# A change to a kernel

A Trainium2 kernel in raw Bass. Each change is traced through the code before it is run; then its result is given, and at the end why.

## The inputs

The reference program's inputs, by name, type and shape:

~~~text
x: float32 [2, 1024, 256]
ctx_1024: float32 [2, 77, 256]
g_xattn: float32 [1]
g_ffn: float32 [1]
L0_xattn_Wq: float32 [256, 256]
L0_xattn_bq: float32 [256]
L0_xattn_Wk: float32 [256, 256]
L0_xattn_bk: float32 [256]
L0_xattn_Wv: float32 [256, 256]
L0_xattn_bv: float32 [256]
L0_ffn_gamma: float32 [256]
L0_ffn_beta: float32 [256]
L0_ffn_router_w: float32 [8, 256]
L0_ffn_W1: float32 [8, 256, 1024]
L0_ffn_W2: float32 [8, 1024, 256]
~~~

## The kernel

This version passes the check below.

~~~python
from contextlib import ExitStack
import concourse.bass as bass
from concourse import mybir
ALU = mybir.AluOpType
ACT = mybir.ActivationFunctionType
AX = mybir.AxisListType
F32, F16, BF16, I32 = mybir.dt.float32, mybir.dt.float16, mybir.dt.bfloat16, mybir.dt.int32
P = 128
B, S, D = 2, 1024, 256
C = 77
KD = D // P
NT = B * S // P
G = 4
NG = NT // G
E, H = 8, 1024
HC = H // P
TOP = 2
PAIRS = TOP * NT
TILES = (TOP * B * S + E * (P - 1)) // P
EPS = 1e-5
TEMP = 1.5
BETA = 1.0 / D ** 0.5
FILL = [[], [1, 2], [3, 4], [5, 6], [7, 8]]
LATE_UPPER = [[9, 10, 11], [], [12], [13], [14], [15]]
LATE_LOWER = [[9, 10], [11], [12], [13], [14], [15]]
W_SCALE, X_SCALE, H_SCALE = 64.0, 16.0, 16.0
CHUNK = KD * H
NW = 2 * E
NSTAGE = 3
PEELED = len(LATE_LOWER)
WARM = [20, 8, 20, 10]
UNUSED = TOP * B * S
SURE = 37
def gated_attention_moe(nc, x, ctx, g_x, g_f, wq, bq, wk, bk, wv, bv, gamma, beta, router, w1, w2, out):
    with ExitStack() as stack:
        def sb(name, shape, dt=F32):
            return stack.enter_context(nc.sbuf_tensor(name, shape, dt))
        def sem(name):
            return stack.enter_context(nc.semaphore(name))
        u_rows = nc.dram_tensor("u_rows", [B * S, D], F32, kind="Internal").ap()
        z_rows = nc.dram_tensor("z_rows", [B * S + P, D], F32, kind="Internal").ap()
        w_rows = nc.dram_tensor("w_rows", [UNUSED + P, 1], F32, kind="Internal").ap()
        ps = stack.enter_context(nc.psum_tensor("ps", [P, 8, 512], F32))
        w_hi = sb("w_hi", [P, NW * CHUNK], F16)
        w_lo = sb("w_lo", [P, NW * CHUNK], F16)
        stage = sb("stage", [P, NSTAGE, CHUNK])
        xs = sb("xs", [P, NT, D])
        arena = sb("arena", [P, 7168])
        def view(start, cols, dt=F32):
            return arena[:, start:start + cols].bitcast(dt) if dt != F32 else arena[:, start:start + cols]
        xT = view(1024, KD * 512).rearrange("p (k t) -> p k t", k=KD)
        uT = view(2048, KD * 512).rearrange("p (k t) -> p k t", k=KD)
        ub = view(3072, 2 * G * D).rearrange("p (n i d) -> p n i d", n=2, i=G)
        pr = view(5120, 2 * G * C).rearrange("p (n i c) -> p n i c", n=2, i=G)
        pT = view(5760, 512)
        late_hi = w_hi[:, (NW - 2) * CHUNK:].bitcast(F32)
        late_lo = w_lo[:, (NW - 2) * CHUNK:].bitcast(F32)
        wq_sb = late_lo[:, 0:512].rearrange("p (k n) -> p k n", k=KD)
        wk_sb = late_lo[:, 512:1024].rearrange("p (k n) -> p k n", k=KD)
        wv_sb = late_lo[:, 1024:1536].rearrange("p (k n) -> p k n", k=KD)
        wqT = late_lo[:, 1536:2048].rearrange("p (m d) -> p m d", m=KD)
        ctx_sb = late_hi[:, 0:512].rearrange("p (b d) -> p b d", b=B)
        xn = [ap.rearrange("p (i d) -> p i d", i=G) for ap in (view(0, G * D), late_lo[:, 0:G * D])]
        rows = late_hi[:, 512:768]
        ctxT = late_hi[:, 768:768 + KD * B * C].rearrange("p (k c) -> p k c", k=KD)
        kT = late_hi[:, 1088:1088 + KD * B * C].rearrange("p (k c) -> p k c", k=KD)
        at_tile = view(0, PAIRS * TILES // 2, BF16).rearrange("p (k t a) -> p k t a", k=TOP, t=NT)
        coded = view(640, PAIRS * 2 * TILES // 2, BF16).rearrange("p (k t c a) -> p k t c a", k=TOP, t=NT, c=2)
        at_lane = view(1920, PAIRS * P // 2, BF16).rearrange("p (n b) -> p n b", n=PAIRS)
        tot = view(3968, E * NT).rearrange("p (e t) -> p e t", e=E)
        cum = view(4096, E * NT).rearrange("p (e t) -> p e t", e=E)
        pos = view(4224, NT * E).rearrange("p (t e) -> p t e", e=E)
        picked = view(4352, PAIRS * E).rearrange("p (k t e) -> p k t e", k=TOP, t=NT)
        ecmp = view(4608, TILES * E)[0:1].rearrange("p (a e) -> p a e", a=TILES)
        slot = view(4920, 3 * PAIRS).rearrange("p (n c) -> p n c", n=3)
        slot_i = view(5016, 3 * PAIRS, I32).rearrange("p (n c) -> p n c", n=3)
        code = view(5112, 2 * TILES).rearrange("p (n c) -> p n c", n=2)
        dstf = view(5190, 2 * TILES).rearrange("p (n c) -> p n c", n=2)
        slot_i2 = view(5308, TILES, I32)
        etab_f = view(5268, TILES)[0:1]
        ug = view(0, 3 * D).rearrange("p (s d) -> p s d", s=3)
        xf = view(768, D).rearrange("p (k t) -> p k t", k=KD)
        xh = view(1024, 3 * D // 2, F16).rearrange("p (s k t) -> p s k t", s=3, k=KD)
        xl = view(1408, 3 * D // 2, F16).rearrange("p (s k t) -> p s k t", s=3, k=KD)
        hs = view(1792, H)
        hh = view(2816, H // 2, F16)
        hl = view(3328, H // 2, F16)
        ys = view(3840, 3 * D).rearrange("p (s d) -> p s d", s=3)
        ident = sb("ident", [P, P])
        before = sb("before", [P, P], BF16)
        ones_b = sb("ones_b", [P, P], BF16)
        ones_f = sb("ones_f", [P, P])
        lane_no = sb("lane_no", [P, P], BF16)
        tile_no = sb("tile_no", [P, TILES])
        choice_lane = sb("choice_lane", [P, TOP])
        expert_no = sb("expert_no", [P, G, E])
        ttile_no = sb("ttile_no", [P, NT])
        unused_row = sb("unused_row", [P, TILES])
        expo = sb("expo", [P, G])
        vectors = sb("vectors", [P, D + 2 + B * C + E])
        bv_sb, g_sb = vectors[:, 0:D], vectors[:, D:D + 2]
        s_bias = vectors[:, D + 2:D + 2 + B * C]
        r_bias = vectors[:, D + 2 + B * C:]
        tg = sb("tg", [P, 2])
        cols = sb("cols", [P, KD, 12])
        v_sb = sb("v_sb", [P, B * D])
        gk = sb("gk", [P, KD, B * C])
        rg = sb("rg", [P, KD, E])
        gb16 = sb("gb16", [P, KD, 2])
        stats = sb("stats", [P, G, 6])
        mv = sb("mv", [P, 2, 2, G, 2])
        var1 = sb("var1", [P, 2, G])
        rstd1 = sb("rstd1", [P, 2, G])
        var2 = sb("var2", [P, 2, NG, G])
        rstd2 = sb("rstd2", [P, 2, NG, G])
        less_mean = sb("less_mean", [P, NG, G])
        u_bias = sb("u_bias", [P, NG, G])
        res_scale = sb("res_scale", [P, 3, NG, G])
        small = sb("small", [P, 4, G])
        lg = sb("lg", [P, G, E])
        top = sb("top", [P, NT, E])
        top_no = sb("top_no", [P, NT, E], mybir.dt.uint32)
        sel = sb("sel", [P, TOP, NT, E])
        sel_sum = sb("sel_sum", [P, NT * E], BF16)
        edge = sb("edge", [P, E + 1])
        ecnt = sb("ecnt", [P, 4, E])
        ecnt_i = sb("ecnt_i", [P, 2, E], I32)
        pair = sb("pair", [P, TILES], I32)
        src = sb("src", [P, TILES], I32)
        dst = sb("dst", [P, TILES], I32)
        slot_w = sb("slot_w", [P, 3])
        etab = sb("etab", [1, TILES + 1], I32)
        smx = sb("smx", [P, 2, NT])
        wts = sb("wts", [P, TOP, NT])
        x_in = [sem(f"x_in{g}") for g in range(NG)]
        rows_in, wq_in, wk_in, wv_in, vectors_in = (sem(n) for n in ("rows_in", "wq_in", "wk_in", "wv_in", "vectors_in"))
        w_in = [sem(f"w_in{n}") for n in range(NSTAGE)]
        const_made, const_chain = sem("const_made"), sem("const_chain")
        w_hi_made, w_lo_made = sem("w_hi_made"), sem("w_lo_made")
        setup_pe, setup_copied, vectors_made = sem("setup_pe"), sem("setup_copied"), sem("vectors_made")
        ident_made, gates_made = sem("ident_made"), sem("gates_made")
        stats1, pow1, xn_made = sem("stats1"), sem("pow1"), sem("xn_made")
        x_turned, xT_made = sem("x_turned"), sem("xT_made")
        scored, centred, exped = sem("scored"), sem("centred"), sem("exped")
        p_turned, pT_made, attended = sem("p_turned"), sem("pT_made"), sem("attended")
        x2_made, stats2, pow_chain, pow2, pow3, u_made = (sem(n) for n in ("x2_made", "stats2", "pow_chain", "pow2", "pow3", "u_made"))
        warm_made, res_coded = sem("warm_made"), sem("res_coded")
        u_written = [sem(f"u_written{g}") for g in range(NG)]
        u_turned, uT_made = sem("u_turned"), sem("uT_made")
        logits_done, logits_read, ranked = sem("logits_done"), sem("logits_read"), sem("ranked")
        counted, coded_made, coded_out, index_made = (sem(n) for n in ("counted", "coded_made", "coded_out", "index_made"))
        res_made = sem("res_made")
        w_centred, w_exped = sem("w_centred"), sem("w_exped")
        at_tile_made, lanes_made, etab_made, codes_made = (
            sem(n) for n in ("at_tile_made", "lanes_made", "etab_made", "codes_made"))
        dve_step = sem("dve_step")
        gathered = [sem(f"gathered{s}") for s in range(3)]
        scattered = [sem(f"scattered{s}") for s in range(3)]
        uT_ready, xf_made, xh_made, x_ready = sem("uT_ready"), sem("xf_made"), sem("xh_made"), sem("x_ready")
        h_ready, silu_done, hT_ready = sem("h_ready"), sem("silu_done"), sem("hT_ready")
        hh_made, split_done = sem("hh_made"), sem("split_done")
        y_ready, y_out = sem("y_ready"), sem("y_out")
        z_written, weights_made, w_written, dst_made, all_added, out_written = (
            sem(n) for n in ("z_written", "weights_made", "w_written", "dst_made", "all_added", "out_written"))
        weighed = [sem(f"weighed{s}") for s in range(3)]
        N_ROWS, N_VECTORS = 6, 3
        N_CONST = 10
        x_view = x.rearrange("b (p i) d -> b p i d", p=P)
        u_view = u_rows.rearrange("(p t) d -> p t d", p=P)
        def group(ap, g):
            return ap[g // 2, :, G * (g % 2):G * (g % 2) + G, :]
        def weight_source(n):
            e = n // 2
            if n % 2 == 0:
                return w1[e].rearrange("(k p) n -> p k n", p=P)
            return w2[e].rearrange("(c p) n -> p c n", p=P)
        def run_tiles(eng, engine, step, finish):
            for j in range(PEELED):
                step(j, j % 3, j // 3)
            turns = (SURE - PEELED) // 3
            with eng.Fori(0, turns) as i:
                for t in range(3):
                    step(i * 3 + (PEELED + t), t, i + PEELED // 3)
            for j in range(PEELED + 3 * turns, SURE):
                step(j, j % 3, j // 3)
            eng.wait_ge(etab_made, 1)
            with eng.If(tiles_used(engine) > SURE):
                for j in range(SURE, TILES):
                    step(j, j % 3, j // 3)
                finish(TILES)
            with eng.Else():
                finish(SURE)
        def tiles_used(engine):
            return nc.values_load(etab[0:1, TILES:TILES + 1], engines=(engine,), min_val=0, max_val=TILES,
                                  skip_runtime_bounds_check_because="a count of tiles, which the shapes bound")
        def late(which, j):
            return which[j] if isinstance(j, int) and j < PEELED else []
        block = stack.enter_context(nc.Block())
        @block.sync
        def _(sp):
            def load_x(g):
                sp.dma_start(xs[:, G * g:G * g + G, :], group(x_view, g)).then_inc(x_in[g], 16)
            load_x(0)
            for w_sb, w, landed in ((wk_sb, wk, wk_in), (wq_sb, wq, wq_in), (wv_sb, wv, wv_in)):
                sp.dma_start(w_sb, w.rearrange("(k p) n -> p k n", p=P)).then_inc(landed, 16)
            load_x(1)
            for g in range(2, NG):
                load_x(g)
            for n in range(NW):
                if n >= NSTAGE:
                    sp.wait_ge(w_hi_made, n - NSTAGE + 1)
                    sp.wait_ge(w_lo_made, n - NSTAGE + 1)
                shape = "p (k n) -> p k n"
                sp.dma_start(stage[:, n % NSTAGE].rearrange(shape, k=KD if n % 2 == 0 else HC),
                             weight_source(n)).then_inc(w_in[n % NSTAGE], 16)
            sp.wait_ge(all_added, 1)
            for b in range(B):
                sp.dma_start(out[b].rearrange("(p i) d -> p i d", p=P),
                             z_rows[0:B * S].rearrange("(p b i) d -> b p i d", p=P, b=B)[b]).then_inc(out_written, 16)
            sp.wait_ge(out_written, 16 * B)
        @block.gpsimd
        def _(pool):
            pool.memset(ident[:], 0.0).then_inc(const_chain, 1)
            pool.wait_ge(const_chain, 1)
            pool.affine_select(out=ident[:], in_=ident[:], compare_op=ALU.not_equal, fill=1.0, base=0,
                               pattern=[[-1, P]], channel_multiplier=1).then_inc(ident_made, 1)
            pool.memset(vectors[:], 0.0).then_inc(vectors_made, 1)
            pool.memset(ones_b[:], 1.0).then_inc(warm_made, 1)
            pool.wait_ge(vectors_made, 1)
            pool.dma_start(bv_sb[0:1], bv.unsqueeze(0)).then_inc(vectors_in, 16)
            pool.dma_start(g_sb[0:1, 0:1], g_x.unsqueeze(0)).then_inc(vectors_in, 16)
            pool.dma_start(g_sb[0:1, 1:2], g_f.unsqueeze(0)).then_inc(vectors_in, 16)
            pool.memset(expo[:], -0.5).then_inc(const_made, 1)
            pool.memset(ones_f[:], 1.0).then_inc(const_made, 1)
            pool.wait_ge(const_made, 1)
            def power_x(g):
                pool.wait_ge(stats1, g + 1)
                pool.tensor_tensor(rstd1[:, g % 2], var1[:, g % 2], expo[:], ALU.pow).then_inc(pow1, 1)
            def power_x2(g):
                pool.wait_ge(stats2, g + 1)
                pool.tensor_tensor(rstd2[:, 0, g], var2[:, 0, g], expo[:], ALU.pow).then_inc(pow_chain, 1)
                pool.wait_ge(pow_chain, g + 1)
                pool.tensor_tensor(u_bias[:, g], less_mean[:, g], rstd2[:, 0, g], ALU.mult).then_inc(pow2, 1)
                pool.tensor_tensor(rstd2[:, 1, g], var2[:, 1, g], expo[:], ALU.pow).then_inc(pow3, 1)
            power_x(0)
            power_x(1)
            pool.memset(edge[:, 0:1], 0.0).then_inc(const_made, 1)
            pool.memset(before[:], 1.0).then_inc(const_chain, 1)
            pool.wait_ge(const_chain, 2)
            pool.affine_select(out=before[:], in_=before[:], compare_op=ALU.is_gt, fill=0.0, base=0,
                               pattern=[[1, P]], channel_multiplier=-1).then_inc(const_made, 1)
            def numbers(ap, pattern, base, channel):
                pool.iota(ap, pattern=pattern, base=base, channel_multiplier=channel,
                          allow_small_or_imprecise_dtypes=True).then_inc(const_made, 1)
            numbers(lane_no[:], [[1, P]], 0, 0)
            numbers(tile_no[:], [[1, TILES]], 0, 0)
            numbers(choice_lane[:], [[P, TOP]], 1, 1)
            numbers(ttile_no[:], [[1, NT]], 0, 0)
            numbers(expert_no[:], [[0, G], [1, E]], 0, 0)
            numbers(unused_row[:], [[0, TILES]], UNUSED + NT, 1)
            for t in range(NG):
                if t + 2 < NG:
                    power_x(t + 2)
                power_x2(t)
            for k in range(TOP):
                pool.wait_ge(at_tile_made, k + 1)
                pool.tensor_tensor(coded[:, k, :, 1], at_tile[:, k],
                                   ttile_no[:].unsqueeze(2).to_broadcast([P, NT, TILES]), ALU.mult).then_inc(codes_made, 1)
            def gather(j):
                col = min(j, TILES - 1)
                pool.indirect_dma_start(out=ug[:, j % 3], out_offset=None, in_=u_rows,
                                        in_offset=bass.IndirectOffsetOnAxis(ap=src[:, col:col + 1], axis=0)
                                        ).then_inc(gathered[j % 3], 16)
            for g in range(NG):
                pool.wait_ge(u_written[g], 16)
            pool.wait_ge(index_made, 1)
            for j in range(3):
                gather(j)
            def weigh(j):
                pool.indirect_dma_start(out=slot_w[:, j % 3:j % 3 + 1], out_offset=None, in_=w_rows,
                                        in_offset=bass.IndirectOffsetOnAxis(ap=pair[:, j:j + 1], axis=0)
                                        ).then_inc(weighed[j % 3], 16)
            pool.wait_ge(w_written, 32)
            for j in range(3):
                weigh(j)
            pool.wait_ge(z_written, 32)
            pool.wait_ge(dst_made, 1)
            def add_rows(j):
                pool.wait_ge(y_out, j + 1)
                if j > 0:
                    pool.wait_ge(scattered[(j - 1) % 3], 16 * ((j - 1) // 3 + 1))
                pool.indirect_dma_start(out=z_rows, out_offset=bass.IndirectOffsetOnAxis(ap=dst[:, j:j + 1], axis=0),
                                        in_=ys[:, j % 3], in_offset=None, compute_op=ALU.add).then_inc(scattered[j % 3], 16)
            for j in range(SURE):
                if j + 3 < TILES:
                    pool.wait_ge(uT_ready, j + 1)
                    gather(j + 3)
                add_rows(j)
                if j + 3 < TILES:
                    weigh(j + 3)
            pool.wait_ge(etab_made, 1)
            with pool.If(tiles_used(mybir.EngineType.Pool) > SURE):
                pool.wait_ge(uT_ready, TILES - 2)
                gather(TILES)
                for j in range(SURE, TILES):
                    add_rows(j)
                pool.wait_ge(scattered[(TILES - 1) % 3], 16 * ((TILES - 1) // 3 + 1))
            with pool.Else():
                pool.wait_ge(scattered[(SURE - 1) % 3], 16 * ((SURE - 1) // 3 + 1))
                for j in range(SURE, TILES):
                    pool.wait_ge(gathered[j % 3], 16 * (j // 3 + 1))
                    pool.wait_ge(weighed[j % 3], 16 * (j // 3 + 1))
            pool.memset(edge[:, E:E + 1], 0.0).then_inc(all_added, 1)
        @block.scalar
        def _(act):
            def upper(n):
                act.wait_ge(w_in[n % NSTAGE], 16 * (n // NSTAGE + 1))
                act.activation(w_hi[:, n * CHUNK:(n + 1) * CHUNK], stage[:, n % NSTAGE], ACT.Copy,
                               scale=W_SCALE).then_inc(w_hi_made, 1)
            def copy(to, of):
                act.activation(to, of, ACT.Copy).then_inc(setup_copied, 1)
            def turned_x(g):
                act.wait_ge(x_turned, g + 1)
                for k in range(KD):
                    act.activation(xT[:, k], ps[:, k], ACT.Copy).then_inc(xT_made, 1)
            def load_rows(to, of):
                act.dma_start(to, of).then_inc(rows_in, 16)
            load_rows(ctx_sb[0:C], ctx.rearrange("b c d -> c b d"))
            load_rows(rows[0:1], bq.unsqueeze(0))
            load_rows(rows[1:2], bk.unsqueeze(0))
            load_rows(rows[2:3], gamma.unsqueeze(0))
            load_rows(rows[3:4], beta.unsqueeze(0))
            load_rows(rows[4:12], router)
            act.wait_ge(setup_pe, 1)
            copy(cols[:].rearrange("p k n -> p (k n)"), ps[:, 7, 0:24])
            copy(ctxT, ps[:, 6, 0:KD * B * C].rearrange("p (k c) -> p k c", k=KD))
            act.wait_ge(setup_pe, 2)
            copy(wqT, ps[:, 4].rearrange("p (m d) -> p m d", m=KD))
            act.wait_ge(setup_pe, 3)
            act.wait_ge(setup_copied, 1)
            for m in range(KD):
                act.activation(kT[:, m], ps[:, 5, m * B * C:(m + 1) * B * C], ACT.Identity,
                               bias=cols[:, m, 1:2]).then_inc(setup_copied, 1)
            turned_x(0)
            act.wait_ge(setup_pe, 4)
            copy(gk[:], ps[:, 4, 0:KD * B * C].rearrange("p (k c) -> p k c", k=KD))
            act.wait_ge(vectors_made, 1)
            copy(s_bias[0:1], ps[0:1, 7, 32:32 + B * C])
            copy(r_bias[0:1], ps[0:1, 7, 200:208])
            for k in range(KD):
                act.activation(rg[:, k], cols[:, k, 4:12], ACT.Copy, scale=cols[:, k, 2:3]).then_inc(setup_copied, 1)
            act.activation(gb16[:], cols[:, :, 2:4], ACT.Copy, scale=X_SCALE).then_inc(setup_copied, 1)
            act.wait_ge(setup_pe, 5)
            copy(v_sb[0:C], ps[0:C, 3])
            act.activation(tg[:], ps[:, 5, 400:402], ACT.Tanh).then_inc(gates_made, 1)
            def norm_u(g):
                act.wait_ge(pow2, g + 1)
                if g >= 2:
                    act.wait_ge(u_written[g - 2], 16)
                for i in range(G):
                    ins = act.activation(ub[:, g % 2, i], xs[:, G * g + i], ACT.Identity, bias=u_bias[:, g, i:i + 1],
                                         scale=rstd2[:, 0, g, i:i + 1])
                ins.then_inc(u_made, 1)
            def turned_u(g):
                act.wait_ge(u_made, g + 1)
                act.dma_start(u_view[:, G * g:G * g + G, :], ub[:, g % 2]).then_inc(u_written[g], 16)
                act.wait_ge(u_turned, g + 1)
                for k in range(KD):
                    act.activation(uT[:, k], ps[:, 6 + k], ACT.Copy).then_inc(uT_made, 1)
            for t in range(NG):
                for n in FILL[t]:
                    upper(n)
                if t >= 1:
                    norm_u(t - 1)
                act.wait_ge(centred, t + 1)
                act.activation(pr[:, t % 2], pr[:, t % 2], ACT.Exp, scale=BETA).then_inc(exped, 1)
                if t >= 1:
                    turned_u(t - 1)
                act.wait_ge(p_turned, t + 1)
                act.activation(pT[0:C], ps[0:C, 3], ACT.Copy).then_inc(pT_made, 1)
                if t + 1 < NG:
                    turned_x(t + 1)
            for n in FILL[NG]:
                upper(n)
            norm_u(NG - 1)
            turned_u(NG - 1)
            act.wait_ge(res_coded, 1)
            for t in range(NT):
                act.activation(xs[:, t], xs[:, t], ACT.Identity, bias=res_scale[:, 2, t // G, t % G:t % G + 1],
                               scale=res_scale[:, 1, t // G, t % G:t % G + 1]).then_inc(res_made, 1)
            act.wait_ge(res_made, NT)
            act.dma_start(z_rows[0:B * S].rearrange("(p t) d -> p t d", p=P), xs[:]).then_inc(z_written, 16)
            act.dma_start(z_rows[B * S:B * S + P], xs[:, 0]).then_inc(z_written, 16)
            for k in range(TOP):
                act.wait_ge(at_tile_made, k + 1)
                act.activation(coded[:, k, :, 0], at_tile[:, k], ACT.Copy, scale=choice_lane[:, k:k + 1]).then_inc(lanes_made, 1)
            act.wait_ge(w_centred, 1)
            act.activation(top[:], top[:], ACT.Exp, scale=1.0 / TEMP).then_inc(w_exped, 1)
            def upper_hidden(j):
                for half in range(2):
                    part = slice(512 * half, 512 * half + 512)
                    act.wait_ge(hT_ready, j * 2 + (half + 1))
                    act.activation(hh[:, part], ps[:, 2 + half], ACT.Copy, scale=H_SCALE).then_inc(hh_made, 1)
            def step(j, s, turn):
                if not isinstance(j, int) or j > 0:
                    upper_hidden(j - 1)
                for half in range(2):
                    act.wait_ge(h_ready, j * 2 + (half + 1))
                    act.activation(hs[:, 512 * half:512 * half + 512], ps[:, half], ACT.Silu,
                                   scale=1.0 / (W_SCALE * X_SCALE)).then_inc(silu_done, 1)
                for n in late(LATE_UPPER, j + 1):
                    upper(n)
            act.activation(small[:, 0, 0:1], edge[:, 0:1], ACT.Silu)
            act.wait_ge(weights_made, 1)
            act.dma_start(w_rows[0:UNUSED].rearrange("(k p t) o -> p k (t o)", k=TOP, p=P), wts[:]).then_inc(w_written, 16)
            act.dma_start(w_rows[UNUSED:UNUSED + P], edge[:, 0:1]).then_inc(w_written, 16)
            for n in late(LATE_UPPER, 0):
                upper(n)
            def finish(n):
                upper_hidden(n - 1)
            run_tiles(act, mybir.EngineType.Activation, step, finish)
        @block.vector
        def _(dve):
            steps = [0]
            def link(ins):
                steps[0] += 1
                ins.then_inc(dve_step, 1)
                dve.wait_ge(dve_step, steps[0])
            def lower(n):
                dve.wait_ge(w_hi_made, n + 1)
                dve.scalar_tensor_tensor(out=w_lo[:, n * CHUNK:(n + 1) * CHUNK], in0=stage[:, n % NSTAGE],
                                         scalar=W_SCALE, in1=w_hi[:, n * CHUNK:(n + 1) * CHUNK],
                                         op0=ALU.mult, op1=ALU.subtract).then_inc(w_lo_made, 1)
            def moments(g, which):
                for i in range(G):
                    ins = dve.bn_stats(stats[:, i], xs[:, G * g + i])
                link(ins)
                for i in range(G):
                    ins = dve.bn_aggr(mv[:, which, g % 2, i], stats[:, i])
                link(ins)
            def variance_x(g):
                dve.wait_ge(x_in[g], 16)
                moments(g, 0)
                dve.tensor_scalar(var1[:, g % 2], mv[:, 0, g % 2, :, 1], EPS, None, ALU.add).then_inc(stats1, 1)
            def norm_x(g):
                if g == 1:
                    dve.wait_ge(setup_pe, 3)
                if g >= 2:
                    dve.wait_ge(x_turned, g - 1)
                dve.wait_ge(pow1, g + 1)
                for i in range(G):
                    ins = dve.tensor_scalar(xn[g % 2][:, i], xs[:, G * g + i], mv[:, 0, g % 2, i, 0:1],
                                            rstd1[:, g % 2, i:i + 1], ALU.subtract, ALU.mult)
                ins.then_inc(xn_made, 1)
            def centre(g):
                dve.wait_ge(scored, g + 1)
                scores = ps[:, 2, 0:G * C].rearrange("p (i c) -> p i c", i=G)
                link(dve.tensor_reduce(small[:, 0], scores, AX.X, ALU.max))
                dve.tensor_tensor(pr[:, g % 2], scores, small[:, 0].unsqueeze(2).to_broadcast([P, G, C]),
                                  ALU.subtract).then_inc(centred, 1)
            def attend(g):
                dve.wait_ge(exped, g + 1)
                link(dve.tensor_reduce(small[:, 1], pr[:, g % 2], AX.X, ALU.add))
                link(dve.reciprocal(small[:, 2], small[:, 1]))
                if g == 0:
                    dve.wait_ge(gates_made, 1)
                link(dve.tensor_scalar(small[:, 3], small[:, 2], tg[:, 0:1], None, ALU.mult))
                dve.wait_ge(attended, g + 1)
                for i in range(G):
                    row = xs[:, G * g + i]
                    ins = dve.scalar_tensor_tensor(out=row, in0=ps[:, 4 + i // 2, D * (i % 2):D * (i % 2) + D],
                                                   scalar=small[:, 3, i:i + 1], in1=row, op0=ALU.mult, op1=ALU.add)
                ins.then_inc(x2_made, 1)
                dve.wait_ge(x2_made, g + 1)
                moments(g, 1)
                mean, var = mv[:, 1, g % 2, :, 0], mv[:, 1, g % 2, :, 1]
                dve.tensor_scalar(var2[:, 0, g], var, 1.0 + EPS, EPS * EPS, ALU.mult, ALU.add)
                dve.tensor_scalar(less_mean[:, g], mean, -1.0, None, ALU.mult)
                dve.tensor_scalar(var2[:, 1, g], var, EPS, None, ALU.add).then_inc(stats2, 1)
            def choose(g):
                own = slice(G * g, G * g + G)
                dve.wait_ge(logits_done, g + 1)
                dve.tensor_copy(lg[:], ps[:, 3, 0:G * E].rearrange("p (i e) -> p i e", i=G)).then_inc(logits_read, 1)
                dve.wait_ge(logits_read, g + 1)
                for i in range(G):
                    ins = dve.max(top[:, G * g + i], lg[:, i])
                link(ins)
                for i in range(G):
                    ins = dve.max_index(top_no[:, G * g + i], top[:, G * g + i], lg[:, i])
                link(ins)
                for k in range(TOP):
                    ins = dve.tensor_tensor(sel[:, k, own], expert_no[:],
                                            top_no[:, own, k:k + 1].to_broadcast([P, G, E]), ALU.is_equal)
                link(ins)
                dve.tensor_tensor(sel_sum[:, G * E * g:G * E * (g + 1)].rearrange("p (i e) -> p i e", i=G),
                                  sel[:, 0, own], sel[:, 1, own], ALU.add).then_inc(ranked, 1)
            variance_x(0)
            variance_x(1)
            norm_x(0)
            norm_x(1)
            dve.wait_ge(w_in[0], 16)
            dve.tensor_scalar(w_hi[:, 0:CHUNK], stage[:, 0], W_SCALE, None, ALU.mult).then_inc(w_hi_made, 1)
            lower(0)
            for t in range(NG):
                centre(t)
                if t + 2 < NG:
                    variance_x(t + 2)
                for n in FILL[t]:
                    lower(n)
                if t + 2 < NG:
                    norm_x(t + 2)
                attend(t)
                if t == 1:
                    dve.wait_ge(const_made, N_CONST)
                if t >= 1:
                    choose(t - 1)
            dve.wait_ge(pow3, NG)
            link(dve.tensor_scalar(res_scale[:, 0], rstd2[:, 1], tg[:, 1:2], None, ALU.mult))
            dve.tensor_scalar(res_scale[:, 1], res_scale[:, 0], 1.0, None, ALU.add)
            dve.tensor_tensor(res_scale[:, 2], res_scale[:, 0], less_mean[:], ALU.mult).then_inc(res_coded, 1)
            for n in FILL[NG]:
                lower(n)
            choose(NG - 1)
            for g in (NG - 2, NG - 1):
                dve.wait_ge(u_written[g], 16)
            dve.wait_ge(counted, 1)
            link(dve.tensor_copy(tot, ps[:, 7, NT * E:2 * NT * E].rearrange("p (t e) -> p e t", e=E)))
            flat = "p e t -> p (e t)"
            link(dve.tensor_tensor_scan(cum.rearrange(flat), ones_f[:], tot.rearrange(flat), 0.0, ALU.mult, ALU.add))
            link(dve.tensor_copy(edge[:, 1:E + 1], cum[:, :, NT - 1]))
            link(dve.tensor_tensor(ecnt[:, 0], edge[:, 1:E + 1], edge[:, 0:E], ALU.subtract))
            link(dve.tensor_scalar(ecnt_i[:, 0], ecnt[:, 0], float(P - 1), None, ALU.add))
            link(dve.tensor_scalar(ecnt_i[:, 1], ecnt_i[:, 0], 7, None, ALU.arith_shift_right))
            link(dve.tensor_scalar(ecnt[:, 1], ecnt_i[:, 1], 1.0, None, ALU.max))
            link(dve.tensor_tensor_scan(ecnt[:, 2], ones_f[:, 0:E], ecnt[:, 1], 0.0, ALU.mult, ALU.add))
            link(dve.tensor_tensor(ecnt[:, 3], ecnt[:, 2], ecnt[:, 1], ALU.subtract))
            link(dve.scalar_tensor_tensor(out=ecnt[:, 3], in0=ecnt[:, 3], scalar=float(P), in1=edge[:, 0:E],
                                          op0=ALU.mult, op1=ALU.subtract))
            link(dve.tensor_tensor(cum, cum, tot, ALU.subtract))
            link(dve.tensor_tensor(cum, cum, ecnt[:, 3].unsqueeze(2).to_broadcast([P, E, NT]), ALU.add))
            link(dve.tensor_tensor(pos, ps[:, 7, 0:NT * E].rearrange("p (t e) -> p t e", e=E),
                                   cum.rearrange("p e t -> p t e"), ALU.add))
            for k in range(TOP):
                ins = dve.tensor_tensor(picked[:, k], sel[:, k], pos, ALU.mult)
            link(ins)
            link(dve.tensor_reduce(slot[:, 0], picked.rearrange("p k t e -> p (k t) e"), AX.X, ALU.add))
            link(dve.tensor_copy(slot_i[:, 0], slot[:, 0]))
            dve.tensor_scalar(slot_i[:, 1], slot_i[:, 0], 7, None, ALU.arith_shift_right)
            link(dve.tensor_scalar(slot_i[:, 2], slot_i[:, 0], P - 1, None, ALU.bitwise_and))
            link(dve.tensor_copy(slot[:, 1:3], slot_i[:, 1:3]))
            tile_of = slot[:, 1].rearrange("p (k t) -> p k t", k=TOP)
            for k in range(TOP):
                ins = dve.tensor_tensor(at_tile[:, k], tile_no[:].unsqueeze(1).to_broadcast([P, NT, TILES]),
                                        tile_of[:, k].unsqueeze(2).to_broadcast([P, NT, TILES]), ALU.is_equal)
                ins.then_inc(at_tile_made, 1)
            for n in range(PAIRS):
                ins = dve.tensor_scalar(at_lane[:, n], lane_no[:], slot[:, 2, n:n + 1], None, ALU.is_equal)
                if n % 8 == 7:
                    ins.then_inc(coded_made, 1)
            dve.wait_ge(coded_out, 1)
            link(dve.tensor_copy(code.rearrange("p c a -> p (c a)"), ps[:, 7, 256:256 + 2 * TILES]))
            dve.scalar_tensor_tensor(out=dstf[:, 0], in0=code[:, 0], scalar=0.0, in1=unused_row[:], op0=ALU.is_equal, op1=ALU.mult)
            link(dve.scalar_tensor_tensor(out=dstf[:, 1], in0=code[:, 0], scalar=float(NT), in1=code[:, 1],
                                          op0=ALU.mult, op1=ALU.add))
            link(dve.scalar_tensor_tensor(out=pair[:], in0=dstf[:, 1], scalar=float(-NT), in1=dstf[:, 0],
                                          op0=ALU.add, op1=ALU.add))
            dve.tensor_scalar(src[:], pair[:], B * S - 1, None, ALU.bitwise_and).then_inc(index_made, 1)
            link(dve.tensor_scalar(slot_i2, pair[:], 12, 11, ALU.arith_shift_right, ALU.arith_shift_left))
            dve.wait_ge(index_made, 1)
            dve.tensor_tensor(dst[:], src[:], slot_i2, ALU.add).then_inc(dst_made, 1)
            dve.tensor_tensor(ecmp, tile_no[0:1].unsqueeze(2).to_broadcast([1, TILES, E]),
                              ecnt[0:1, 2].unsqueeze(1).to_broadcast([1, TILES, E]), ALU.is_ge).then_inc(dve_step, 1)
            steps[0] += 1
            dve.wait_ge(dve_step, steps[0])
            link(dve.tensor_reduce(etab_f, ecmp, AX.X, ALU.add))
            dve.tensor_copy(etab[:, TILES:TILES + 1], ecnt[0:1, 2, E - 1:E])
            dve.tensor_scalar(etab[:, 0:TILES], etab_f, float(E - 1), float(2 * CHUNK), ALU.min, ALU.mult).then_inc(etab_made, 1)
            link(dve.tensor_copy(smx[:, 0], top[:, :, 0]))
            dve.tensor_tensor(top[:], top[:], smx[:, 0].unsqueeze(2).to_broadcast([P, NT, E]), ALU.subtract).then_inc(w_centred, 1)
            dve.wait_ge(w_exped, 1)
            link(dve.tensor_reduce(smx[:, 1], top[:], AX.X, ALU.add))
            link(dve.reciprocal(smx[:, 0], smx[:, 1]))
            link(dve.tensor_scalar(smx[:, 1], smx[:, 0], tg[:, 1:2], 1.0 / (W_SCALE * H_SCALE), ALU.mult, ALU.mult))
            for k in range(TOP):
                ins = dve.tensor_tensor(wts[:, k], top[:, :, k], smx[:, 1], ALU.mult)
            ins.then_inc(weights_made, 1)
            def prepare(j, s):
                dve.wait_ge(uT_ready, j + 1)
                for k in range(KD):
                    ins = dve.tensor_scalar(xf[:, k], ps[:, 6, k * P:(k + 1) * P], gb16[:, k, 0:1], gb16[:, k, 1:2],
                                            ALU.mult, ALU.add)
                ins.then_inc(xf_made, 1)
                dve.wait_ge(xf_made, j + 1)
                dve.tensor_copy(xh[:, s], xf).then_inc(xh_made, 1)
                dve.wait_ge(xh_made, j + 1)
                dve.tensor_tensor(xl[:, s], xf, xh[:, s], ALU.subtract).then_inc(x_ready, 1)
            def evacuate(j, s, turn):
                dve.wait_ge(y_ready, j + 1)
                if not isinstance(turn, int) or turn > 0:
                    dve.wait_ge(scattered[s], turn * 16)
                dve.wait_ge(weighed[s], turn * 16 + 16)
                dve.tensor_scalar(ys[:, s], ps[:, 7, 0:D], slot_w[:, s:s + 1], None, ALU.mult).then_inc(y_out, 1)
            def lower_hidden(j):
                for half in range(2):
                    part = slice(512 * half, 512 * half + 512)
                    dve.wait_ge(hh_made, j * 2 + (half + 1))
                    dve.scalar_tensor_tensor(out=hl[:, part], in0=ps[:, 2 + half], scalar=H_SCALE, in1=hh[:, part],
                                             op0=ALU.mult, op1=ALU.subtract).then_inc(split_done, 1)
            def step(j, s, turn):
                if not isinstance(j, int) or j > 1:
                    evacuate(j - 2, (s + 1) % 3, turn - (s < 2))
                if not isinstance(j, int) or j > 0:
                    lower_hidden(j - 1)
                prepare(j + 1, (s + 1) % 3)
                for n in late(LATE_LOWER, j):
                    lower(n)
            prepare(0, 0)
            def finish(n):
                evacuate(n - 2, (n - 2) % 3, (n - 2) // 3)
                lower_hidden(n - 1)
                evacuate(n - 1, (n - 1) % 3, (n - 1) // 3)
            run_tiles(dve, mybir.EngineType.DVE, step, finish)
        @block.tensor
        def _(pe):
            def keep_warm(times, bank):
                for _ in range(times):
                    pe.matmul(ps[:, bank].rearrange("p (n q) -> p n q", n=4), ones_b[:],
                              ones_b[:].unsqueeze(1).to_broadcast([P, 4, P]), start=True, stop=True)
            pe.wait_ge(warm_made, 1)
            keep_warm(WARM[0], 2)
            pe.wait_ge(ident_made, 1)
            pe.wait_ge(rows_in, 16 * N_ROWS)
            for k in range(KD):
                pe.transpose(ps[:, 7, 12 * k:12 * k + 12], rows[0:12, k * P:(k + 1) * P], ident[0:12, 0:12])
            for k in range(KD):
                for b in range(B):
                    n = (k * B + b) * C
                    ins = pe.transpose(ps[:, 6, n:n + C], ctx_sb[0:C, b, k * P:(k + 1) * P], ident[0:C, 0:C])
            ins.then_inc(setup_pe, 1)
            pe.wait_ge(wq_in, 16)
            for m in range(KD):
                for k in range(KD):
                    ins = pe.transpose(ps[:, 4, (m * KD + k) * P:(m * KD + k + 1) * P], wq_sb[:, k, m * P:(m + 1) * P], ident[:])
            ins.then_inc(setup_pe, 1)
            pe.wait_ge(wk_in, 16)
            pe.wait_ge(setup_copied, 2)
            for m in range(KD):
                for k in range(KD):
                    ins = pe.matmul(ps[:, 5, m * B * C:(m + 1) * B * C], wk_sb[:, k, m * P:(m + 1) * P], ctxT[:, k],
                                    start=(k == 0), stop=(k == KD - 1))
            ins.then_inc(setup_pe, 1)
            def turn_x(g):
                pe.wait_ge(xn_made, g + 1)
                for i in range(G):
                    for k in range(KD):
                        ins = pe.transpose(ps[:, k, i * P:(i + 1) * P], xn[g % 2][:, i, k * P:(k + 1) * P], ident[:])
                ins.then_inc(x_turned, 1)
            def score(g):
                if g >= 1:
                    pe.wait_ge(centred, g)
                b = g // 2
                pe.matmul(ps[:, 2, 0:G * C].rearrange("p (i c) -> p i c", i=G), ones_f[:],
                          s_bias[:, b * C:(b + 1) * C].unsqueeze(1).to_broadcast([P, G, C]), start=True, stop=False)
                pe.wait_ge(xT_made, KD * (g + 1))
                for i in range(G):
                    for k in range(KD):
                        ins = pe.matmul(ps[:, 2, i * C:(i + 1) * C], xT[:, k, i * P:(i + 1) * P],
                                        gk[:, k, b * C:(b + 1) * C], start=False, stop=(i == G - 1 and k == KD - 1))
                ins.then_inc(scored, 1)
            def turn_p(g):
                pe.wait_ge(exped, g + 1)
                if g >= 2:
                    pe.wait_ge(logits_read, g - 1)
                for i in range(G):
                    ins = pe.transpose(ps[0:C, 3, i * P:(i + 1) * P], pr[:, g % 2, i], ident[:])
                ins.then_inc(p_turned, 1)
            def attend(g):
                pe.wait_ge(pT_made, g + 1)
                if g >= 1:
                    pe.wait_ge(x2_made, g)
                for i in range(G):
                    ins = pe.matmul(ps[:, 4 + i // 2, D * (i % 2):D * (i % 2) + D], pT[0:C, i * P:(i + 1) * P],
                                    v_sb[0:C, (g // 2) * D:(g // 2 + 1) * D], start=True, stop=True)
                ins.then_inc(attended, 1)
            def turn_u(g):
                pe.wait_ge(u_made, g + 1)
                for k in range(KD):
                    for i in range(G):
                        ins = pe.transpose(ps[:, 6 + k, i * P:(i + 1) * P], ub[:, g % 2, i, k * P:(k + 1) * P], ident[:])
                ins.then_inc(u_turned, 1)
            def route(g):
                if g >= 1:
                    pe.wait_ge(logits_read, g)
                o = ps[:, 3, 0:G * E]
                pe.matmul(o.rearrange("p (i e) -> p i e", i=G), ones_f[:], r_bias.unsqueeze(1).to_broadcast([P, G, E]),
                          start=True, stop=False)
                pe.wait_ge(uT_made, KD * (g + 1))
                for i in range(G):
                    for k in range(KD):
                        ins = pe.matmul(o[:, i * E:(i + 1) * E], uT[:, k, i * P:(i + 1) * P], rg[:, k],
                                        start=False, stop=(i == G - 1 and k == KD - 1))
                ins.then_inc(logits_done, 1)
            turn_x(0)
            pe.wait_ge(setup_copied, 5)
            for k in range(KD):
                for m in range(KD):
                    pe.matmul(ps[:, 4, k * B * C:(k + 1) * B * C], wqT[:, m, k * P:(k + 1) * P], kT[:, m],
                              start=(m == 0), stop=(m == KD - 1))
            for m in range(KD):
                pe.matmul(ps[0:1, 7, 32:32 + B * C], cols[:, m, 0:1], kT[:, m], start=(m == 0), stop=(m == KD - 1))
            for k in range(KD):
                ins = pe.matmul(ps[0:1, 7, 200:208], cols[:, k, 3:4], cols[:, k, 4:12], start=(k == 0), stop=(k == KD - 1))
            ins.then_inc(setup_pe, 1)
            pe.wait_ge(const_made, 2)
            pe.wait_ge(setup_copied, 7)
            score(0)
            pe.wait_ge(wv_in, 16)
            pe.wait_ge(vectors_in, 16 * N_VECTORS)
            for b in range(B):
                for k in range(KD):
                    pe.matmul(ps[0:C, 3, b * D:(b + 1) * D], ctxT[:, k, b * C:(b + 1) * C], wv_sb[:, k],
                              start=(k == 0), stop=False)
                pe.matmul(ps[0:C, 3, b * D:(b + 1) * D], ones_f[:, 0:C], bv_sb, start=False, stop=True)
            pe.matmul(ps[:, 5, 400:402], ones_f[:], g_sb, start=True, stop=True).then_inc(setup_pe, 1)
            pe.wait_ge(setup_copied, 12)
            pe.wait_ge(gates_made, 1)
            for t in range(NG):
                keep_warm(WARM[1], 0)
                if t >= 1:
                    turn_u(t - 1)
                turn_p(t)
                if t + 1 < NG:
                    turn_x(t + 1)
                attend(t)
                if t >= 1:
                    route(t - 1)
                if t + 1 < NG:
                    score(t + 1)
            keep_warm(WARM[2], 0)
            turn_u(NG - 1)
            route(NG - 1)
            pe.wait_ge(ranked, NG)
            pe.matmul(ps[:, 7, 0:NT * E], before[:], sel_sum[:], start=True, stop=True)
            pe.matmul(ps[:, 7, NT * E:2 * NT * E], ones_b[:], sel_sum[:], start=True, stop=True).then_inc(counted, 1)
            for n in range(PAIRS):
                if n % 8 == 0:
                    pe.wait_ge(coded_made, n // 8 + 1)
                if n % NT == 0:
                    pe.wait_ge(codes_made, n // NT + 1)
                    pe.wait_ge(lanes_made, n // NT + 1)
                ins = pe.matmul(ps[:, 7, 256:256 + 2 * TILES], at_lane[:, n],
                                coded[:, n // NT, n % NT].rearrange("p c a -> p (c a)"),
                                start=(n == 0), stop=(n == PAIRS - 1))
            ins.then_inc(coded_out, 1)
            def turn_rows(j, s, turn):
                pe.wait_ge(gathered[s], (turn + 1) * 16)
                if not isinstance(j, int) or j > 0:
                    pe.wait_ge(x_ready, j)
                for k in range(KD):
                    ins = pe.transpose(ps[:, 6, k * P:(k + 1) * P], ug[:, s, k * P:(k + 1) * P], ident[:])
                ins.then_inc(uT_ready, 1)
            def hidden(j, s, at):
                pe.wait_ge(x_ready, j + 1)
                if j_of(j) is not None:
                    pe.wait_ge(w_lo_made, 2 * min(j_of(j), E - 1) + 2)
                for half in range(2):
                    o = ps[:, half]
                    for k in range(KD):
                        part = bass.ds(at + (k * H + half * 512), 512)
                        pe.matmul(o, xh[:, s, k], w_hi[:, part], start=(k == 0), stop=False)
                        pe.matmul(o, xh[:, s, k], w_lo[:, part], start=False, stop=False)
                        ins = pe.matmul(o, xl[:, s, k], w_hi[:, part], start=False, stop=(k == KD - 1))
                    ins.then_inc(h_ready, 1)
            def turn_hidden(j):
                for c in range(HC):
                    if c % 4 == 0:
                        pe.wait_ge(silu_done, j * 2 + (c // 4 + 1))
                    ins = pe.transpose(ps[:, 2 + c // 4, (c % 4) * P:(c % 4 + 1) * P], hs[:, c * P:(c + 1) * P], ident[:])
                    if c % 4 == 3:
                        ins.then_inc(hT_ready, 1)
            def back(j, at):
                pe.wait_ge(split_done, j * 2 + 2)
                if not isinstance(j, int) or j > 0:
                    pe.wait_ge(y_out, j)
                o = ps[:, 7, 0:D]
                for c in range(HC):
                    part = bass.ds(at + (CHUNK + c * D), D)
                    hi, lo = hh[:, c * P:(c + 1) * P], hl[:, c * P:(c + 1) * P]
                    pe.matmul(o, hi, w_hi[:, part], start=(c == 0), stop=False)
                    pe.matmul(o, hi, w_lo[:, part], start=False, stop=False)
                    ins = pe.matmul(o, lo, w_hi[:, part], start=False, stop=(c == HC - 1))
                ins.then_inc(y_ready, 1)
            def j_of(j):
                return j if isinstance(j, int) else None
            def place(j):
                return nc.values_load(etab[0:1, bass.ds(j, 1)] if not isinstance(j, int) else etab[0:1, j:j + 1],
                                      engines=(mybir.EngineType.PE,), min_val=0, max_val=(E - 1) * 2 * CHUNK,
                                      skip_runtime_bounds_check_because="the table's entries are clamped to the experts")
            known = {}
            def step(j, s, turn):
                turn_rows(j + 1, (s + 1) % 3, turn + (s == 2))
                if j_of(j) != 0:
                    turn_hidden(j - 1)
                if j_of(j) is None and s == 0:
                    pe.wait_ge(w_lo_made, NW)
                if (j_of(j) is None and s == 0) or (j_of(j) is not None and j > PEELED):
                    known["last"] = place(j - 1)
                at = place(j)
                hidden(j, s, at)
                if j_of(j) != 0:
                    back(j - 1, known["last"])
                known["last"] = at
            keep_warm(WARM[3], 0)
            pe.wait_ge(etab_made, 1)
            turn_rows(0, 0, 0)
            def finish(n):
                turn_hidden(n - 1)
                back(n - 1, place(n - 1))
            run_tiles(pe, mybir.EngineType.PE, step, finish)
_INS = ["x", "ctx_1024", "g_xattn", "g_ffn", "L0_xattn_Wq", "L0_xattn_bq", "L0_xattn_Wk", "L0_xattn_bk",
        "L0_xattn_Wv", "L0_xattn_bv", "L0_ffn_gamma", "L0_ffn_beta", "L0_ffn_router_w", "L0_ffn_W1", "L0_ffn_W2"]
def kernel(**inputs):
    import numpy as _np
    import concourse.bacc as _bacc
    from concourse import mybir as _mybir
    from concourse.bass_utils import run_bass_kernel_spmd as _run
    nc = _bacc.Bacc("TRN2", target_bir_lowering=False, num_devices=1)
    arrays, args = {}, []
    for name in _INS:
        a = _np.ascontiguousarray(inputs[name])
        arrays[f"in_{name}"] = a
        args.append(nc.dram_tensor(f"in_{name}", a.shape, _mybir.dt.from_np(a.dtype), kind="ExternalInput").ap())
    out = nc.dram_tensor("out_0", (B, S, D), F32, kind="ExternalOutput").ap()
    gated_attention_moe(nc, *args, out)
    r = _run(nc, [arrays], core_ids=[0])
    return r.results[0]["out_0"]
~~~

## The check

Each version is built for the chip and then run in the instruction-level simulator with its race detector on. The run must end, and the outputs must be finite and agree with the reference within bounds. A version can fail by a data race, a semaphore race, a deadlock, NaN or inf, wrong values, a read of memory that it has not written, or a refusal by the build. The simulator fills memory that was never written with NaN and refuses most reads of bytes that still belong to an earlier tile.

## Change 1, to the kernel above

~~~diff
--- before.py
+++ after.py
@@ -20,7 +20,7 @@
 EPS = 1e-5
 TEMP = 1.5
 BETA = 1.0 / D ** 0.5
-FILL = [[], [1, 2], [3, 4], [5, 6], [7, 8]]
+FILL = [[1], [2], [3, 4], [5, 6], [7, 8]]
 LATE_UPPER = [[9, 10, 11], [], [12], [13], [14], [15]]
 LATE_LOWER = [[9, 10], [11], [12], [13], [14], [15]]
 W_SCALE, X_SCALE, H_SCALE = 64.0, 16.0, 16.0
@@ -28,7 +28,7 @@
 NW = 2 * E
 NSTAGE = 3
 PEELED = len(LATE_LOWER)
-WARM = [20, 8, 20, 10]
+WARM = [20, 8, 20, 10, 0, 0]
 UNUSED = TOP * B * S
 SURE = 37
 def gated_attention_moe(nc, x, ctx, g_x, g_f, wq, bq, wk, bk, wv, bv, gamma, beta, router, w1, w2, out):
@@ -350,9 +350,6 @@
             for k in range(KD):
                 act.activation(rg[:, k], cols[:, k, 4:12], ACT.Copy, scale=cols[:, k, 2:3]).then_inc(setup_copied, 1)
             act.activation(gb16[:], cols[:, :, 2:4], ACT.Copy, scale=X_SCALE).then_inc(setup_copied, 1)
-            act.wait_ge(setup_pe, 5)
-            copy(v_sb[0:C], ps[0:C, 3])
-            act.activation(tg[:], ps[:, 5, 400:402], ACT.Tanh).then_inc(gates_made, 1)
             def norm_u(g):
                 act.wait_ge(pow2, g + 1)
                 if g >= 2:
@@ -374,6 +371,10 @@
                     norm_u(t - 1)
                 act.wait_ge(centred, t + 1)
                 act.activation(pr[:, t % 2], pr[:, t % 2], ACT.Exp, scale=BETA).then_inc(exped, 1)
+                if t == 0:
+                    act.wait_ge(setup_pe, 5)
+                    copy(v_sb[0:C], ps[0:C, 3])
+                    act.activation(tg[:], ps[:, 5, 400:402], ACT.Tanh).then_inc(gates_made, 1)
                 if t >= 1:
                     turned_u(t - 1)
                 act.wait_ge(p_turned, t + 1)
@@ -725,12 +726,13 @@
             pe.wait_ge(setup_copied, 12)
             pe.wait_ge(gates_made, 1)
             for t in range(NG):
-                keep_warm(WARM[1], 0)
                 if t >= 1:
+                    keep_warm(WARM[1], 0)
                     turn_u(t - 1)
                 turn_p(t)
                 if t + 1 < NG:
                     turn_x(t + 1)
+                keep_warm(WARM[4], 2)
                 attend(t)
                 if t >= 1:
                     route(t - 1)
@@ -813,6 +815,7 @@
             keep_warm(WARM[3], 0)
             pe.wait_ge(etab_made, 1)
             turn_rows(0, 0, 0)
+            keep_warm(WARM[5], 0)
             def finish(n):
                 turn_hidden(n - 1)
                 back(n - 1, place(n - 1))
~~~

### Trace

1. The diff, in order.
- `FILL[0]` becomes `[1]` and `FILL[1]` becomes `[2]`: chunk 1's upper and lower halves move from trip 1 to trip 0 on ScalarE and VectorE. This touches `stage[:,1]`, `w_hi`/`w_lo` chunk 1, `w_in[1]`, `w_hi_made`, `w_lo_made`.
- `WARM` gains two zero entries.
- ScalarE loses `wait_ge(setup_pe, 5)`, the `v_sb` copy (bank 3) and the `tg` Tanh (bank 5) before the loop. They return in trip 0 after the Exp (`setup_copied`, `gates_made`).
- TensorE: `keep_warm(WARM[1], 0)` is skipped at t=0. `keep_warm(WARM[4], 2)` is added before `attend`, and `keep_warm(WARM[5], 0)` after `turn_rows(0, 0, 0)`.

2. Does chunk 1's new place overwrite live bytes? CHUNK = 2·1024 = 2048. Chunk 1 is columns 2048..4095 of `w_hi` and `w_lo`. The setup aliases start at `(NW - 2) * CHUNK` = 28672. They are disjoint. `upper(1)` waits `w_in[1] >= 16`, the first load into stage slot 1. The reload of slot 1 is n=4, which waits both `w_hi_made` and `w_lo_made` at 2. The bytes are free.

3. Who increments `w_hi_made`? VectorE once, for chunk 0: `dve.tensor_scalar(w_hi[:, 0:CHUNK], ...).then_inc(w_hi_made, 1)`. ScalarE does so in every `upper(n)` from n=1. Two engines share the counter, so its values name chunks only if VectorE's increment comes before ScalarE's first.

4. Before the change, was that order forced? ScalarE's first `upper(1)` came in trip 1, after trip 0's `act.wait_ge(centred, 1)`. VectorE increments `centred` in `centre(0)`, issued after `lower(0)`, whose `dve.wait_ge(w_hi_made, 1)` could at that time be met only by VectorE's own increment. Hence chunk 0's increment preceded `centred` = 1, and that preceded `upper(1)`. The order held.

5. After the change, trip 0 on ScalarE runs `for n in FILL[t]: upper(n)` before `act.wait_ge(centred, 1)`. What has ScalarE waited on by then? `setup_pe` 1, 2, 3, `setup_copied` 1, `x_turned` 1, `setup_pe` 4, `vectors_made` 1, then `w_in[1]` 16. Each is traced for a path from VectorE's chunk 0 write.
- `x_turned` 1 needs `xn_made` 1, from `norm_x(0)`, which VectorE issues before `norm_x(1)` and before `dve.wait_ge(w_in[0], 16)`.
- `setup_pe` 4 needs `turn_x(0)`, `setup_copied` 5 and matmuls on `kT`, `wqT`, `cols`. None uses chunk 0 of `w_hi`.
- `vectors_made` is Pool's.
- `w_in[1]` is a DMA completion. SP issues n=0 and n=1 without waits. Even `w_in[0]` landed would not mean that VectorE has written chunk 0.
No path exists. The `setup_pe` 5 wait that moved would not have supplied one either: its matmuls need `xT_made`, `wv_in`, `vectors_in`.

6. Can the wrong increment meet a wait? VectorE may be held at `setup_pe` 3 or `pow1` 2 while ScalarE proceeds. ScalarE's `upper(1)` completes: `w_hi_made` = 1. VectorE then issues the chunk 0 `tensor_scalar` and `lower(0)` with `dve.wait_ge(w_hi_made, 1)`, which is already satisfied. `lower(0)` reads `w_hi[:, 0:2048]` as `in1` while the preceding instruction may still be writing it. Is the same queue enough? The Trainium skill's VectorE page says the DRAIN does not make a same-engine read-after-write safe and that a semaphore removes the stale read. So the wait at 1 can be met by either of two unordered increments, and the bytes it guards are exposed. SP's `wait_ge(w_hi_made, 1)` for n=3 is ambiguous too, though its `w_lo_made` wait still covers slot 0.

7. Does later use recover the count? `lower(1)` waits `w_hi_made >= 2`, which needs both increments, so that wait is sound. `upper(2)` in trip 1 comes after `centred` 1, and the count must pass 2 before `lower(1)` proceeds. The ambiguity is confined to value 1.

8. Does the moved `v_sb`/Tanh block form a cycle? Trip 0's Exp needs `centred` 1, which needs `scored` 1. `score(0)` needs `setup_copied` 7 and `xT_made` 2. ScalarE's counts are 2 copies, `wqT` 3, `kT` 5, `gk` 6, `s_bias` 7, `r_bias` 8, `rg` 10, `gb16` 11, all before the loop. So score(0) runs, centre(0) runs, Exp runs, then `v_sb` makes 12 and `gates_made` 1. TensorE waits for those before trip 0's `turn_p`, and ScalarE's `p_turned` wait follows. VectorE's `attend(0)` waits `gates_made` after `exped` 1. There is no cycle.

9. Banks for the moved reads: bank 3 is next written by `turn_p(0)`, behind `setup_copied` 12. Bank 5's next write is `attend(0)`, behind `gates_made`. VectorE's centre(0) uses bank 2 only. These are closed.

10. Warm-ups: `range(0)` issues nothing for `WARM[4]` and `WARM[5]`. The t=0 batch that is dropped wrote only bank 0 scratch and carried no wait. `turn_x(1)` rewrites banks 0 and 1 after `xT_made` 2, already waited in `score(0)`.

11. Can `lower(1)` in trip 0 block? VectorE holds there until `upper(1)`, which needs no VectorE result beyond `xn_made` 1. It drains.

12. Weighing: the ending, shapes and banks hold. The fault is `w_hi_made` value 1, which VectorE's chunk 0 and ScalarE's `upper(1)` can each supply with nothing ordering them. It is unordered on every schedule, even if VectorE happens to win on time. The unguarded read of `w_hi` chunk 0 is its possible consequence and ranks second. The forecast is a semaphore race on `w_hi_made`.

Verdict before the run: it fails with a semaphore race (chance of passing: 7 in 100).

### Result

The version failed with a semaphore race.

~~~text
SemaphoreRace: Activation (I-683) increments semaphore 114:w_hi_made from 1 to 2 and is not ordered after SP (I-63)'s wait for it >= 1, which can be met by DVE (I-999) (incremented it to 1) and also by this update: on hardware the wait may pass after either.
~~~

## Trying a fix

Steps 5 and 6 found it: ScalarE's 1-to-2 increment of `w_hi_made` is `upper(1)`, DVE's I-999 is chunk 0, and SP's I-63 is the wait for chunk 3. ScalarE must wait for count 1 before its first `upper`, which covers SP's and VectorE's waits alike.

~~~diff
--- before.py
+++ after.py
@@ -365,4 +365,5 @@
                 for k in range(KD):
                     act.activation(uT[:, k], ps[:, 6 + k], ACT.Copy).then_inc(uT_made, 1)
+            act.wait_ge(w_hi_made, 1)
             for t in range(NG):
                 for n in FILL[t]:
~~~

Only VectorE can meet the new wait, since ScalarE has not incremented `w_hi_made` yet. Every ScalarE increment then follows the one that the waits at 1 count. The new risk is a cycle, but chunk 0 needs only `setup_pe` 3, `pow1` 2 and `w_in[0]`, none dependent on later ScalarE work. `w_lo_made` has one writer, and the moved `v_sb` and Tanh block stays guarded by `setup_copied` 12 and `gates_made`. Chance of passing: 94 in 100.

The patched version passed the check.

The run confirms that the increments of `w_hi_made` are now ordered and the program ends; the patched version was not run on a chip. The patch cures the fault and keeps `FILL[0]` as `[1]`, but gives up overlap of `upper(1)` with VectorE's chunk 0 write. "ScalarE must wait" is too strong: a semaphore for chunk 0 would serve.

## Why change 1 failed

The rule behind the message: an increment that a wait could count, but need not, has to be ordered after that wait or after the increments it counted. Before the change `centred` 1 gave that order, because VectorE raises it after its chunk 0 increment.

On a chip SP's wait is backed by `w_lo_made`. But `dve.wait_ge(w_hi_made, n + 1)` in `lower(0)` has the same ambiguity. If ScalarE comes first, `lower(0)` can read a stale tail of `w_hi`, since the Trainium skill's VectorE page says DRAIN does not protect a same-engine read-after-write. That harm is possible, not run.

The trace in hindsight. The forecast was right. Step 5 decided it, by listing ScalarE's waits before `upper(1)` and finding none that follows VectorE's chunk 0 write; step 4 named the lost protection. Step 6 put VectorE's own wait first and SP's second; the message names SP's. One of its examples is false: VectorE cannot still be held at `setup_pe` 3 when `upper(1)` runs, because ScalarE has by then waited for `setup_pe` 4. `pow1` 2 can still hold it, so the finding stands. Rechecked and holding: the `setup_copied` counts 5, 7, 11 and 12, SP's value 2 for n=4, and step 7's "confined to value 1". The stale read of `w_hi`, ranked second, is closed in the patched version, where only VectorE's increment can bring the count to 1. The failing result settles that the two increments are unordered, not which comes first on a chip. It did not settle step 8's absence of a cycle, but the patched version keeps that block and its run ended.

To carry over. When work that increments a semaphore shared by two engines is moved earlier, list the mover's waits up to its new place and check that one of them still follows the other engine's increment, or that the moved increment comes after every wait that it could meet in the other's place; the count at such a wait names the other engine's chunk only if one of these orders holds.
